# A change to a kernel

A Trainium2 kernel in raw Bass. Each change is traced through the code before it is run; then its result is given, and at the end why.

## The inputs

The reference program's inputs, by name, type and shape:

~~~text
x: float32 [1, 128, 128]
ctx_1024: float32 [1, 2048, 128]
mask_Bx1x1xS2_if1: int32 [1, 1, 1, 2048]
L0_xattn_w_sim: float32 [384]
L0_xattn_b_sim: float32 [1]
L0_xattn_W_qv: float32 [512, 128]
L0_xattn_b_qv: float32 [128]
L0_attn_Wq: float32 [128, 128]
L0_attn_bq: float32 [128]
L0_attn_Wk: float32 [128, 128]
L0_attn_bk: float32 [128]
L0_attn_Wv: float32 [128, 128]
L0_attn_bv: float32 [128]
L0_attn_Wo: float32 [128, 128]
L0_attn_bo: float32 [128]
L0_ffn_q_w: float32 [128, 128]
L0_ffn_q_b: float32 [128]
L0_ffn_k_w: float32 [128, 64]
L0_ffn_k_b: float32 [64]
L0_ffn_v_w: float32 [128, 64]
L0_ffn_v_b: float32 [64]
L0_ffn_o_w: float32 [128, 128]
L0_ffn_o_b: float32 [128]
L0_ffn_router_w: float32 [128, 8]
L0_ffn_router_b: float32 [8]
L0_ffn_w1: float32 [8, 128, 256]
L0_ffn_b1: float32 [8, 256]
L0_ffn_w2: float32 [8, 256, 128]
L0_ffn_b2: float32 [8, 128]
L1_xattn_Wq: float32 [128, 128]
L1_xattn_bq: float32 [128]
L1_xattn_Wk: float32 [128, 128]
L1_xattn_bk: float32 [128]
L1_xattn_Wv: float32 [128, 128]
L1_xattn_bv: float32 [128]
L1_xattn_Wo: float32 [128, 128]
L1_xattn_bo: float32 [128]
L1_attn_qkv_weight: float32 [384, 128]
L1_attn_proj_weight: float32 [128, 128]
L1_attn_proj_bias: float32 [128]
L1_ffn_q_nw: float32 [255, 128]
L1_ffn_q_nb: float32 [255]
L1_ffn_q_w1: float32 [256, 128, 16]
L1_ffn_q_b1: float32 [256, 16]
L1_ffn_q_w2: float32 [256, 16, 128]
L1_ffn_q_b2: float32 [256, 128]
L1_ffn_k_nw: float32 [255, 128]
L1_ffn_k_nb: float32 [255]
L1_ffn_k_w1: float32 [256, 128, 16]
L1_ffn_k_b1: float32 [256, 16]
L1_ffn_k_w2: float32 [256, 16, 128]
L1_ffn_k_b2: float32 [256, 128]
L1_ffn_v_nw: float32 [255, 128]
L1_ffn_v_nb: float32 [255]
L1_ffn_v_w1: float32 [256, 128, 16]
L1_ffn_v_b1: float32 [256, 16]
L1_ffn_v_w2: float32 [256, 16, 128]
L1_ffn_v_b2: float32 [256, 128]
L1_ffn_f_nw: float32 [255, 128]
L1_ffn_f_nb: float32 [255]
L1_ffn_f_w1: float32 [256, 128, 16]
L1_ffn_f_b1: float32 [256, 16]
L1_ffn_f_w2: float32 [256, 16, 128]
L1_ffn_f_b2: float32 [256, 128]
L2_xattn_W_q: float32 [128, 128]
L2_xattn_W_k: float32 [128, 128]
L2_xattn_W_v: float32 [128, 128]
L2_xattn_W_o: float32 [128, 128]
L2_xattn_b_o: float32 [128]
L2_attn_Wqkv: float32 [384, 128]
L2_attn_Wout: float32 [128, 128]
L2_attn_Wpos: float32 [16, 4]
L2_attn_coeffs: float32 [4, 101]
L2_ffn_ln1_scale: float32 [128]
L2_ffn_ln1_bias: float32 [128]
L2_ffn_w_qkv: float32 [128, 384]
L2_ffn_b_qkv: float32 [384]
L2_ffn_w_attnproj: float32 [128, 128]
L2_ffn_b_attnproj: float32 [128]
L2_ffn_ln2_scale: float32 [128]
L2_ffn_ln2_bias: float32 [128]
L2_ffn_w_gate: float32 [128, 8]
L2_ffn_b_gate: float32 [8]
L2_ffn_w_fc: float32 [8, 128, 512]
L2_ffn_b_fc: float32 [8, 512]
L2_ffn_w_fcproj: float32 [8, 512, 128]
L2_ffn_b_fcproj: float32 [8, 128]
L3_xattn_w_kv: float32 [128, 2048]
L3_xattn_w_q: float32 [128, 1024]
L3_xattn_w_out1: float32 [1024, 128]
L3_xattn_w_out2: float32 [128, 128]
L3_xattn_gamma: float32 [128]
L3_attn_Wq: float32 [128, 128]
L3_attn_Wk: float32 [128, 128]
L3_attn_Wv: float32 [128, 128]
L3_attn_Wm1: float32 [32, 128]
L3_attn_bm1: float32 [32]
L3_attn_Wm2: float32 [16, 32]
L3_attn_bm2: float32 [16]
L3_attn_Wproj: float32 [128, 128]
L3_attn_Wfc: float32 [512, 128]
L3_attn_Wcp: float32 [128, 512]
L3_ffn_conf_w: float32 [8, 128]
L3_ffn_conf_b: float32 [8]
L3_ffn_gate_w: float32 [8, 512, 128]
L3_ffn_up_w: float32 [8, 512, 128]
L3_ffn_down_w: float32 [8, 128, 512]
L3_ffn_wealth: float32 [8]
~~~

## The kernel

This version passes the check below. Parts that the changes do not touch are left out, as marked.

~~~python
from contextlib import ExitStack
import numpy as np
import concourse.bass as bass
from concourse import mybir
F32 = mybir.dt.float32
BF16 = mybir.dt.bfloat16
F32R = mybir.dt.float32r
I32 = mybir.dt.int32
ALU = mybir.AluOpType
ACT = mybir.ActivationFunctionType
AX = mybir.AxisListType
P = 128
CTX = 2048
KT_N = CTX // P
BANK = 512
NB = CTX // BANK
H = 16
# ... lines 18 to 20 left out
DEPTH = 8
# ... lines 22 to 65 left out
STAGES = ("l0x", "l0a", "l0f", "l1x", "l1a", "l1f", "l2x", "l2a", "l2f", "l3x", "l3a", "l3f")
# ... lines 67 to 70 left out
        self.sem, self.order, self.value, self.taken = sem, [], {}, 0
    def plan(self, *names):
        for n in names:
            assert n not in self.value, n
            self.order.append(n)
            self.value[n] = len(self.order)
    def at(self, name):
        return self.value[name]
    def now(self, name):
        assert self.order[self.taken] == name, (self.order[self.taken], name)
        self.taken += 1
        return 1
def build(nc, dram, out, scratch):
    ctx = ExitStack()
    with ctx:
# ... lines 86 to 89 left out
        ps = ctx.enter_context(nc.psum_tensor("banks", [P, 8, BANK], F32))
# ... lines 91 to 100 left out
        probs = sb("probs", [P, 2, CTX])
        probsT_at = -(-nc.sbuf_base // 32) * 32
        probsT = sb("probsT", [P, 4, BANK])
        xs = sb("xs", [P, 2, P])
        xb = sb("xb", [P, P])
        xn = sb("xn", [P, P])
        xnT = sb("xnT", [P, P])
        tA = sb("tA", [P, P])
        tB = sb("tB", [P, P])
        tC = sb("tC", [P, P])
        tD = sb("tD", [P, P])
        tE = sb("tE", [P, P])
        tF = sb("tF", [P, P])
        tG = sb("tG", [P, P])
        st = sb("st", [P, 6])
        mv = sb("mv", [P, 4])
        half = sb("half", [P, 2])
        one = sb("one", [P, P])
# ... lines 119 to 147 left out
        at = {}
# ... lines 149 to 187 left out
        T, V, A, G = (Steps(sem(n)) for n in ("tensor_steps", "vector_steps", "scalar_steps", "gpsimd_steps"))
        PS, PU, PV, PX = (Steps(sem(n)) for n in ("peak_scores", "turned_scores", "weighed_units", "turned_shifts"))
        VM, VL, VQ, VO = (Steps(sem(n)) for n in ("peaks_found", "quad_peaks", "shifts_placed", "quads_taken"))
        GX, AP_ = (Steps(sem(n)) for n in ("shifts_split", "units_weighted"))
# ... lines 192 to 200 left out
        def vl(dve, ins):
            linked["v"] += 1
            ins.then_inc(v_link, 1)
            dve.wait_ge(v_link, linked["v"])
# ... lines 205 to 218 left out
        def mm(o, lhsT, rhs, start=True, stop=True):
            return nc.tensor.matmul(o, lhsT, rhs, start=start, stop=stop)
# ... lines 221 to 224 left out
        x_at = {n: i % 2 for i, n in enumerate(STAGES)}
# ... lines 226 to 236 left out
        def load(name, dst, src):
            load_n[name] = load_n.get(name, 0) + 16
            nc.sync.dma_start(dst, src).then_inc(loads[name], 16)
# ... lines 240 to 244 left out
            load("first", tiles["first"][:, :], dram["first"])
# ... lines 246 to 277 left out
        def keep(n, bank):
            for _ in range(n):
                mm(ps[:, bank, 0:P], identb[:, :], identb[:, :])
# ... lines 281 to 285 left out
        def norm_vector(dve, tag, src, eps=EPS):
            vl(dve, nc.vector.bn_stats(st[:, :], src))
            vl(dve, nc.vector.bn_aggr(mv[:, 0:2], st[:, :]))
            nc.vector.tensor_scalar(mv[:, 2:3], mv[:, 1:2], eps, None, ALU.add).then_inc(V.sem, V.now(tag + ".var"))
            dve.wait_ge(G.sem, G.at(tag + ".rstd"))
            nc.vector.tensor_scalar(xn[:, :], src, mv[:, 0:1], mv[:, 3:4], ALU.subtract,
                                    ALU.mult).then_inc(V.sem, V.now(tag + ".xn"))
        def norm_gpsimd(pool, tag):
            pool.wait_ge(V.sem, V.at(tag + ".var"))
            nc.gpsimd.tensor_tensor(mv[:, 3:4], mv[:, 2:3], half[:, 0:1], ALU.pow).then_inc(G.sem, G.now(tag + ".rstd"))
        def turn_plan(tag):
            T.plan(tag + ".turned")
            V.plan(tag + ".T")
        def turn_tensor(pe, tag, src, ready, bank=7, n=P):
            pe.wait_ge(V.sem, V.at(ready))
            tr(ps[0:n, bank, 0:P], src, P).then_inc(T.sem, T.now(tag + ".turned"))
        def turn_vector(dve, tag, dst, bank=7, n=P):
            dve.wait_ge(T.sem, T.at(tag + ".turned"))
            nc.vector.tensor_copy(dst[0:n, :], ps[0:n, bank, 0:P]).then_inc(V.sem, V.now(tag + ".T"))
# ... lines 305 to 314 left out
        def end_vector(dve, tag, src, base, ready):
            dve.wait_ge(T.sem, T.at(ready))
            nc.vector.tensor_tensor(xs[:, 1 - x_at[tag], :], src, base, ALU.add).then_inc(V.sem, V.now(tag + ".x"))
# ... lines 318 to 392 left out
        def evacuate(eng, tag, g, c):
# ... lines 394 to 396 left out
            if c < SCALAR_TURNS:
                nc.scalar.copy(probsT[:, c, :], ps[:, 5 + c % 2, :]).then_inc(A.sem, A.now((tag, "e", g, c)))
            else:
                nc.vector.tensor_copy(probsT[:, c, :], ps[:, 5 + c % 2, :]).then_inc(V.sem, V.now((tag, "e", g, c)))
        def ctx_vector(dve, tag, nh, scale, between=None):
            def largest(h):
# ... lines 403 to 407 left out
                nc.vector.tensor_scalar(nmax[:, h:h + 1], small[:, 4:5], scale, None, ALU.mult).then_inc(
# ... lines 409 to 417 left out
        def ctx_scalar(act, tag, nh, scale):
            for g in range(nh):
# ... lines 420 to 422 left out
                for b in QUARTERS:
                    nc.scalar.activation(probs[:, g % 2, b * BANK:(b + 1) * BANK], ring(g, b), ACT.Exp,
                                         bias=nmax[:, g:g + 1], scale=scale,
# ... lines 426 to 442 left out
        def heads_tensor(pe, tag, base, q, k, wv):
# ... lines 444 to 447 left out
            mm(ps[:, 6, 0:P], xnT[:, :], wv).then_inc(T.sem, T.now(tag + ".v"))
# ... lines 449 to 453 left out
        def self_tensor(pe, tag, first=None):
# ... lines 455 to 487 left out
        def self_vector(dve, tag, scale):
            for g in range(4):
# ... lines 490 to 492 left out
                if g % 2:
                    vl(dve, nc.vector.tensor_reduce(m4, s, AX.X, ALU.max))
                    nc.vector.tensor_scalar(m4, m4, -scale, None, ALU.mult).then_inc(V.sem, V.now((tag, "sub", g)))
# ... lines 496 to 504 left out
            nc.vector.tensor_copy(probs[:, 1, 0:BANK], U).then_inc(V.sem, V.now(tag + ".gathered"))
            dve.wait_ge(T.sem, T.at(tag + ".fold"))
            vl(dve, nc.vector.reciprocal(tA[:, :], ps[:, 5, 0:P]))
            nc.vector.tensor_tensor(tB[:, :], ps[:, 4, 0:P], tA[:, :], ALU.mult).then_inc(V.sem, V.now(tag + ".o"))
        def self_scalar(act, tag, scale):
            for g in range(4):
                act.wait_ge(V.sem, V.at((tag, "sub", g)))
                p = probs[:, 1, g * BANK:(g + 1) * BANK]
                if g % 2:
                    for j in range(4):
                        h = 4 * g + j
                        m = nc.scalar.activation(probs[:, 1, h * P:(h + 1) * P], ps[:, g, j * P:(j + 1) * P], ACT.Exp,
                                                 scale=scale, bias=nmax[:, h:h + 1])
# ... lines 518 to 520 left out
            for g in (1, 3):
                act.wait_ge(T.sem, T.at((tag, "t", g)))
                nc.scalar.copy(probsT[:, g, :], ps[:, 4 + g % 2, :]).then_inc(A.sem, A.now((tag, "e", g)))
        def queries_scalar(act, tag, which, scale=1.0):
            act.wait_ge(T.sem, T.at(tag + ".q"))
            if which is None:
                nc.scalar.activation(probs[:, 0, 0:BANK], ps[:, 4, :], ACT.Copy, scale=scale).then_inc(
# ... lines 528 to 530 left out
            for t in range(4):
                m = nc.scalar.activation(qT4[:, t, :], ps[:, 4, t * P:(t + 1) * P], ACT.Identity,
                                         bias=spread_bias[:, which, t:t + 1])
# ... lines 534 to 540 left out
            vl(dve, nc.vector.tensor_tensor(small2[:, :], small2[:, :], at["before"], ALU.mult))
# ... lines 542 to 582 left out
        def moe_scalar(act, tag, func, bias):
            for g in range(tag_groups[tag]):
# ... lines 585 to 590 left out
                else:
                    if g >= 2:
                        act.wait_ge(T.sem, T.at((tag, "o", g - 2)))
                    for j in range(4):
                        m = nc.scalar.activation(probs[:, 1, o + j * P:o + (j + 1) * P], ps[:, g % 2, j * P:(j + 1) * P],
                                                 func, bias=bias[:, 4 * g + j:4 * g + j + 1])
# ... lines 597 to 647 left out
        def l0x():
# ... lines 649 to 670 left out
            def _(pe):
# ... lines 672 to 695 left out
                mm(ps[:, 0, 128:129], tC[0:1, :], one[0:1, 0:1]).then_inc(T.sem, T.now("l0x.batt"))
# ... lines 697 to 701 left out
                mm(ps[:, 5, 0:P], tB[:, :], ident).then_inc(T.sem, T.now("l0x.rd"))
# ... lines 703 to 746 left out
            def _(act):
                act.wait_ge(G.sem, G.at("const"))
                for t in range(4):
                    nc.scalar.copy(keys_r["l1x"][96:128, t, :].rearrange("p (a b) -> p a b", b=P),
                                   bc(one[96:128, :], 1, [32, KT_N, P])).then_inc(A.sem, A.now(("shown", t)))
# ... lines 752 to 756 left out
            def _(pool):
# ... lines 758 to 803 left out
                m.then_inc(G.sem, G.now("wide"))
        def l0a():
# ... lines 806 to 821 left out
            def _(pe):
# ... lines 823 to 830 left out
                mm(ps[:, 5, 300:301], one[96:97, :], seen[96:97, 1:2]).then_inc(T.sem, T.now("mask.any"))
# ... lines 832 to 838 left out
                mm(ps[:, 0, 0:P], tB[:, :], tC[:, :]).then_inc(T.sem, T.now("l0a.kv"))
# ... lines 840 to 842 left out
                pe.wait_ge(V.sem, V.at("l0a.kv"))
                mm(ps[:, 4, 0:P], tD[:, :], tE[:, :]).then_inc(T.sem, T.now("l0a.c"))
                keep(4, 6)
                pe.wait_ge(V.sem, V.at("l0a.c"))
                mm(ps[:, 6, 0:P], tF[:, :], at["w_l0a_o"]).then_inc(T.sem, T.now("l0a.y"))
            def rotate(dve, src, bias, dst, name):
# ... lines 849 to 855 left out
                nc.vector.tensor_tensor(dst[:, :], dst[:, :], tF[:, :], ALU.add).then_inc(V.sem, V.now(name))
                dve.wait_ge(V.sem, V.at(name))
            @on("dve")
            def _(dve):
# ... lines 860 to 865 left out
                nc.vector.tensor_tensor(tC[:, :], ps[:, 4, 0:P], at["l0a_bv"], ALU.add).then_inc(V.sem, V.now("l0a.v"))
# ... lines 867 to 876 left out
                dve.wait_ge(T.sem, T.at("l0a.kv"))
                nc.vector.scalar_tensor_tensor(tD[:, :], ps[:, 0, 0:P], 1.0 / np.sqrt(8.0), at["bm8"], ALU.mult,
                                               ALU.mult).then_inc(V.sem, V.now("l0a.kv"))
                keys_vector(dve, "l1x", at["l1x_bk"], 2, 2, shared)
                dve.wait_ge(T.sem, T.at("l0a.c"))
                nc.vector.tensor_copy(tF[:, :], ps[:, 4, 0:P]).then_inc(V.sem, V.now("l0a.c"))
# ... lines 883 to 892 left out
        def l0f():
# ... lines 894 to 911 left out
            def _(pe):
                pe.wait_ge(G.sem, G.at("wide"))
# ... lines 914 to 925 left out
                mm(ps[:, 7, 0:P], tB[:, :], at["w_l0f_o"]).then_inc(T.sem, T.now("l0f.mla"))
# ... lines 927 to 934 left out
            def _(dve):
# ... lines 936 to 951 left out
                nc.vector.tensor_tensor(tC[:, :], ps[:, 7, 0:P], at["l0f_ob"], ALU.add).then_inc(V.sem, V.now("l0f.mla"))
# ... lines 953 to 985 left out
        def route_gpsimd(pool, tag):
            s = small4
            pool.wait_ge(V.sem, V.at(tag + ".rmax"))
            nc.gpsimd.tensor_tensor(s[:, 0:8], euler[:, :], s[:, 0:8], ALU.pow).then_inc(G.sem, G.now(tag + ".rexp"))
        def mix_vector(dve, tag, comb, base, biases=True):
# ... lines 991 to 996 left out
            for e in range(E):
                last = e == E - 1
                dst = xs[:, 1 - x_at[tag], :] if last else (tE, tF)[e % 2][:, :]
# ... lines 1000 to 1006 left out
        def keys_tensor(pe, tag, wk, b, bank):
            mm(ps[:, bank, :], wk, ctxT[:, b * BANK:(b + 1) * BANK]).then_inc(T.sem, T.now((tag, "kp", b)))
# ... lines 1009 to 1035 left out
        def value_scalar(act, tag, b, bank):
            act.wait_ge(T.sem, T.at((tag, "vp", b)))
            o = values_t[:, 4 * b * VW:4 * (b + 1) * VW].rearrange("p (u w) -> p u w", w=PW)
            nc.scalar.copy(o[:, :, 0:16], ps[:, bank, :].rearrange("p (u w) -> p u w", w=16)).then_inc(
# ... lines 1040 to 1043 left out
        def key_scalar(act, b):
# ... lines 1045 to 1047 left out
            nc.scalar.copy(keysT[:, c], ps[:, KEY_BANKS[b], :]).then_inc(A.sem, A.now(("l2x", "k", b)))
# ... lines 1049 to 1061 left out
        def cross(tag, before, w, scale, masked, q_bias, v_bias, o_bias, pack):
# ... lines 1063 to 1103 left out
            def _(pe):
# ... lines 1105 to 1227 left out
                mm(ps[:, 3, 0:P], tB[:, :], w("o")).then_inc(T.sem, T.now(tag + ".y"))
# ... lines 1229 to 1291 left out
            def _(act):
# ... lines 1293 to 1312 left out
                for u in range(last):
# ... lines 1314 to 1316 left out
                    nc.scalar.activation(probs[:, u % 8 // 4, u % 4 * BANK:(u % 4 + 1) * BANK], ps[:, 4 + u % 3, :], ACT.Exp,
                                         scale=seen[:, 0:1] if masked else scale).then_inc(AP_.sem, AP_.now((tag, u)))
# ... lines 1319 to 1337 left out
        def l1a():
# ... lines 1339 to 1350 left out
            def _(pe):
# ... lines 1352 to 1358 left out
                mm(ps[:, 2, 0:P], xnT[:, :], w[:, 2 * P:3 * P]).then_inc(T.sem, T.now("l1a.qkv"))
# ... lines 1360 to 1362 left out
                mm(ps[:, 4, 0:P], tB[:, :], one[:, :]).then_inc(T.sem, T.now("l1a.kv"))
                keep(7, 7)
                pe.wait_ge(V.sem, V.at("l1a.kv"))
                mm(ps[:, 5, 0:P], tA[:, :], tD[:, :])
                mm(ps[:, 6, 0:P], tA[:, :], tE[:, :]).then_inc(T.sem, T.now("l1a.num"))
# ... lines 1368 to 1373 left out
            def _(dve):
# ... lines 1375 to 1379 left out
                nc.vector.tensor_scalar(tC[:, :], ps[:, 2, 0:P], 0.0, None, ALU.max).then_inc(V.sem, V.now("l1a.qkv"))
                dve.wait_ge(T.sem, T.at("l1a.kv"))
                nc.vector.tensor_tensor(tD[:, :], ps[:, 3, 0:P], at["bm4"], ALU.mult)
                nc.vector.tensor_tensor(tE[:, :], ps[:, 4, 0:P], at["bm4"], ALU.mult).then_inc(V.sem, V.now("l1a.kv"))
# ... lines 1384 to 1386 left out
                nc.vector.tensor_tensor(tF[:, :], ps[:, 5, 0:P], tF[:, :], ALU.mult).then_inc(V.sem, V.now("l1a.o"))
# ... lines 1388 to 1514 left out
        def walk_vector(dve, first, count, name, place=0):
# ... lines 1516 to 1524 left out
            for d in range(1, DEPTH):
                w = 2 ** d
                dst = paths[:, 0:count, :] if d == DEPTH - 1 else \
# ... lines 1528 to 1540 left out
            if first:
                nc.vector.tensor_scalar(leaf_no[:, 4 + first:4 + first + count], at_leaf, 2.0, None, ALU.mult).then_inc(
                    V.sem, V.now(name + ".even"))
                nc.vector.tensor_scalar(leaf_no[:, 8 + first:8 + first + count], at_leaf, 2.0, 1.0, ALU.mult, ALU.add)
            nc.vector.tensor_copy(leaf_no[:, first:first + count], at_leaf).then_inc(V.sem, V.now(name))
        def logits(j):
            return ps[:, 1 + j, 0:NODES]
        def l1f():
# ... lines 1549 to 1572 left out
            turn_plan("l1f.y")
# ... lines 1574 to 1581 left out
            def _(pe):
# ... lines 1583 to 1588 left out
                turn_tensor(pe, "l1f.xh", tA[:, :], "l1f.xh")
                loaded(pe, "node")
                pe.wait_ge(V.sem, V.at("l1f.xh.T"))
                mm(logits(0), xnT[:, :], nodew[:, 0:NODES]).then_inc(T.sem, T.now("l1f.nodeq"))
                for j in range(1, 3):
                    m = mm(logits(j), xnT[:, :], nodew[:, j * NODES:(j + 1) * NODES])
# ... lines 1595 to 1598 left out
                mm(ps[:, 0, 0:P], tC[:, :], tD[:, :]).then_inc(T.sem, T.now("l1f.s"))
                keep(14, 2)
                pe.wait_ge(A.sem, A.at("l1f.p"))
                tr(ps[:, 7, 0:P], tF[:, :]).then_inc(T.sem, T.now("l1f.p.turned"))
                tree_tensor(pe, "v")
                pe.wait_ge(V.sem, V.at("l1f.v"))
                mm(ps[:, 1, 0:P], tG[:, :], tE[:, :]).then_inc(T.sem, T.now("l1f.av"))
                keep(6, 2)
                turn_tensor(pe, "l1f.y", tB[:, :], "l1f.y", 7)
                keep(6, 2)
                pe.wait_ge(V.sem, V.at("l1f.y.T"))
                mm(logits(0), xnT[:, :], nodew[:, 3 * NODES:4 * NODES]).then_inc(T.sem, T.now("l1f.nodef"))
# ... lines 1611 to 1614 left out
            def _(dve):
                dve.wait_ge(V.sem, V.at("l1a.x"))
                norm_vector(dve, "l1f", xs[:, x_at[tag], :])
                dve.wait_ge(V.sem, V.at("l1f.xn"))
                vl(dve, nc.vector.bn_stats(st[:, :], xn[:, :]))
                vl(dve, nc.vector.bn_aggr(mv[:, 0:2], st[:, :]))
                nc.vector.tensor_scalar(mv[:, 2:3], mv[:, 1:2], P / (P - 1.0), None,
                                        ALU.mult).then_inc(V.sem, V.now("l1f.sd"))
                dve.wait_ge(G.sem, G.at("l1f.sd"))
                nc.vector.tensor_scalar(mv[:, 2:3], mv[:, 3:4], 1e-5, None, ALU.add).then_inc(V.sem, V.now("l1f.xx"))
                dve.wait_ge(G.sem, G.at("l1f.xx"))
                nc.vector.tensor_scalar(tA[:, :], xn[:, :], mv[:, 0:1], mv[:, 3:4], ALU.subtract,
                                        ALU.mult).then_inc(V.sem, V.now("l1f.xh"))
                turn_vector(dve, "l1f.xh", xnT)
# ... lines 1629 to 1634 left out
                for n in "qk":
                    tree_hidden(dve, n, tA[:, :])
                    tree_products(dve, n)
                tree_hidden(dve, "v", tA[:, :])
                dve.wait_ge(T.sem, T.at("l1f.s"))
                vl(dve, nc.vector.tensor_reduce(s[:, 0:1], ps[:, 0, 0:P], AX.X, ALU.max))
                nc.vector.tensor_scalar(s[:, 1:2], s[:, 0:1], -1.0 / np.sqrt(float(P)), None,
# ... lines 1642 to 1644 left out
                turn_vector(dve, "l1f.p", tG, 7)
                dve.wait_ge(A.sem, A.at("l1f.p"))
                vl(dve, nc.vector.reciprocal(s[:, 3:4], s[:, 2:3]))
                dve.wait_ge(T.sem, T.at(("o", "v")))
                nc.vector.tensor_tensor(tE[:, :], ps[:, 6, 0:P], tree_bias("v"), ALU.add).then_inc(
                    V.sem, V.now("l1f.v"))
                dve.wait_ge(T.sem, T.at("l1f.av"))
                nc.vector.scalar_tensor_tensor(tB[:, :], ps[:, 1, 0:P], s[:, 3:4], tA[:, :], ALU.mult,
                                               ALU.add).then_inc(V.sem, V.now("l1f.y"))
                turn_vector(dve, "l1f.y", xnT, 7)
                vl(dve, nc.vector.tensor_tensor(xb[:, :], xs[:, x_at[tag], :], tB[:, :], ALU.add))
                dve.wait_ge(T.sem, T.at("l1f.nodef"))
                walk_vector(dve, 3, 1, "l1f.pathf")
                tree_hidden(dve, "f", tB[:, :], True)
                loaded(dve, "leaf2_f")
                vl(dve, nc.vector.tensor_tensor(xb[:, :], xb[:, :], tree_bias("f"), ALU.add))
                dve.wait_ge(A.sem, A.at(("hf", "f")))
                tree_chain(dve, "f", xb[:, :])
                end_vector(dve, tag, ps[:, 7, 0:P], xb[:, :], ("o", "f"))
            @on("act")
            def _(act):
                tree_scalar(act, "q", 8, LW)
                act.wait_ge(T.sem, T.at(("o", "q")))
                nc.scalar.copy(tC[:, :], ps[:, 4, 0:P]).then_inc(A.sem, A.now("l1f.q"))
                tree_scalar(act, "k", 4, LW)
                act.wait_ge(T.sem, T.at(("o", "k")))
                nc.scalar.copy(tD[:, :], ps[:, 5, 0:P]).then_inc(A.sem, A.now("l1f.k"))
                tree_scalar(act, "v", CHAIN, CHAIN + 2)
                act.wait_ge(V.sem, V.at("l1f.m"))
                nc.scalar.activation(tF[:, :], ps[:, 0, 0:P], ACT.Exp, bias=s[:, 1:2], scale=float(1.0 / np.sqrt(P)),
# ... lines 1675 to 1679 left out
            def _(pool):
                norm_gpsimd(pool, "l1f")
                pool.wait_ge(V.sem, V.at("l1f.sd"))
                nc.gpsimd.tensor_tensor(mv[:, 3:4], mv[:, 2:3], half[:, 1:2], ALU.pow).then_inc(G.sem, G.now("l1f.sd"))
                pool.wait_ge(V.sem, V.at("l1f.xx"))
                nc.gpsimd.tensor_tensor(mv[:, 3:4], mv[:, 2:3], half[:, 0:1], ALU.pow).then_inc(G.sem, G.now("l1f.xx"))
# ... lines 1686 to 1698 left out
        def l2a():
# ... lines 1700 to 1709 left out
            def _(pe):
                loaded(pe, "bias")
                def bias(g):
                    mm(ps[:, g, :], at["flip"], biases[:, g * BANK:(g + 1) * BANK], True, False)
                bias(0)
                bias(1)
# ... lines 1716 to 1719 left out
                bias(2)
                bias(3)
                self_tensor(pe, tag, True)
                pe.wait_ge(V.sem, V.at("l2a.o"))
                mm(ps[:, 7, 0:P], tB[:, :], at["w_b.l2a_o"]).then_inc(T.sem, T.now("l2a.y"))
            @on("dve")
            def _(dve):
# ... lines 1727 to 1735 left out
                end_vector(dve, tag, ps[:, 7, 0:P], xs[:, x_at[tag], :], "l2a.y")
            @on("act")
            def _(act):
                queries_scalar(act, tag, None, float(8 ** -0.5))
# ... lines 1740 to 1747 left out
        def l2f():
# ... lines 1749 to 1754 left out
            turn_plan("l2f1.h")
# ... lines 1756 to 1763 left out
            turn_plan("l2f2.h")
# ... lines 1765 to 1775 left out
            def _(pe):
# ... lines 1777 to 1787 left out
                turn_tensor(pe, "l2f1.h", tA[:, :], "l2f1.h", 3)
# ... lines 1789 to 1795 left out
                mm(ps[:, 7, 0:P], tB[:, :], at["w_b.l2f_p"]).then_inc(T.sem, T.now("l2f.ap"))
# ... lines 1797 to 1799 left out
                turn_tensor(pe, "l2f2.h", tB[:, :], "l2f2.h", 6)
                keep(6, 0)
                pe.wait_ge(V.sem, V.at("l2f2.h.T"))
                mm(ps[:, 7, 0:E], xnT[:, :], at["w_b.l2f_g"]).then_inc(T.sem, T.now("l2f.route"))
# ... lines 1804 to 1807 left out
                moe_tensor(pe, tag, at["w_l2f.w1"], None, at["w_l2f.w2"], xnT[:, :], 4, rank)
                pe.wait_ge(V.sem, V.at("l2f.eo"))
                for e in range(E):
                    pe.wait_ge(V.sem, V.at(("l2f.perm", e)))
                    m = mm(ps[:, 6, 0:P], perm[:, e * P:(e + 1) * P], probs[:, 0, e * P:(e + 1) * P], e == 0, e == E - 1)
                m.then_inc(T.sem, T.now("l2f.y"))
            def affine(dve, ready, name, dst, scale, bias):
                dve.wait_ge(V.sem, V.at(ready))
                vl(dve, nc.vector.tensor_tensor(dst[:, :], xn[:, :], scale, ALU.mult))
                nc.vector.tensor_tensor(dst[:, :], dst[:, :], bias, ALU.add).then_inc(V.sem, V.now(name))
            @on("dve")
            def _(dve):
                dve.wait_ge(V.sem, V.at("l2a.x"))
                norm_vector(dve, "l2f", xs[:, x_at[tag], :])
                dve.wait_ge(V.sem, V.at("l2f.xn"))
                vl(dve, nc.vector.tensor_copy(tE[:, :], xn[:, :]))
                norm_vector(dve, "l2f1", tE[:, :])
                nc.vector.tensor_tensor(xb[:, :], tE[:, :], at["l2f_ap"], ALU.add)
                affine(dve, "l2f1.xn", "l2f1.h", tA, at["ln1_s"], at["ln1_b"])
                turn_vector(dve, "l2f1.h", xnT, 3)
# ... lines 1828 to 1835 left out
                self_vector(dve, tag, float(8 ** -0.5))
                dve.wait_ge(T.sem, T.at("l2f.ap"))
                nc.vector.tensor_tensor(tG[:, :], ps[:, 7, 0:P], xb[:, :], ALU.add).then_inc(V.sem, V.now("l2f.x1"))
                dve.wait_ge(V.sem, V.at("l2f.x1"))
                norm_vector(dve, "l2f2", tG[:, :])
                nc.vector.tensor_tensor(xb[:, :], xs[:, x_at[tag], :], tG[:, :], ALU.add)
                affine(dve, "l2f2.xn", "l2f2.h", tB, at["ln2_s"], at["ln2_b"])
                turn_vector(dve, "l2f2.h", xnT, 6)
# ... lines 1844 to 1854 left out
                nc.vector.tensor_tensor(probs[:, 0, 0:BANK], ps[:, 4, :], b2rows[:, 0:BANK], ALU.add)
                nc.vector.tensor_tensor(probs[:, 0, BANK:2 * BANK], ps[:, 5, :], b2rows[:, BANK:],
                                        ALU.add).then_inc(V.sem, V.now("l2f.eo"))
                end_vector(dve, tag, ps[:, 6, 0:P], xb[:, :], "l2f.y")
            @on("act")
            def _(act):
                act.wait_ge(T.sem, T.at("l3x.vo"))
                w4 = w_vo.rearrange("p (c s n) -> p c s n", s=2, n=P)
                for i in range(2):
                    m = nc.scalar.copy(w4[:, :, i, :], ps[:, 4 + 2 * i:6 + 2 * i, :].rearrange("p a (b n) -> p (a b) n", n=P))
                m.then_inc(A.sem, A.now("l3x.vo"))
                queries_scalar(act, tag, 2)
                self_scalar(act, tag, float(8 ** -0.5))
# ... lines 1868 to 1880 left out
        def l3x():
# ... lines 1882 to 1886 left out
            G.plan("l3a.wide")
# ... lines 1888 to 1925 left out
            turn_plan("l3x.1")
# ... lines 1927 to 1949 left out
            def high(act, k):
                act.wait_ge(T.sem, T.at(("l3x.qk", k)))
                for i in range(2):
                    m = nc.scalar.copy(of_group(query_r[:, :], k, i), queries(k, i))
# ... lines 1954 to 1970 left out
            def _(pe):
# ... lines 1972 to 1975 left out
                for k in range(3):
                    for c in range(*groups[k]):
                        m = mm(product(c), at["w_b.l3x_q"][:, c * P:(c + 1) * P], xnT[:, :])
# ... lines 1979 to 1986 left out
                def score(h, b):
                    hi, lo = query_r[:, h * P:(h + 1) * P], query_lo[:, h * P:(h + 1) * P]
                    c = slice(b * BANK, (b + 1) * BANK)
# ... lines 1990 to 1992 left out
                def scores(h, half):
                    if h:
                        pe.wait_ge(A.sem, A.at((tag, "x", h - 1, half)))
                    for b in (2 * half, 2 * half + 1):
                        m = score(h, b)
                    m.then_inc(T.sem, T.now((tag, "s", h, half)))
                def turn(g, c):
# ... lines 2000 to 2005 left out
                    for j in range(4):
                        m = tr(ps[:, 4 + c % 2, j * P:(j + 1) * P], probs[:, g % 2, (4 * c + j) * P:(4 * c + j + 1) * P])
# ... lines 2008 to 2059 left out
                turn_tensor(pe, "l3x.1", tA[:, :], "l3x.1", 4)
                keep(6, 0)
                pe.wait_ge(V.sem, V.at("l3x.1.T"))
                mm(ps[:, 5, 0:P], tB[:, :], at["w_b.l3x_o2"]).then_inc(T.sem, T.now("l3x.2"))
            @on("dve")
            def _(dve):
# ... lines 2066 to 2076 left out
                def largest(h, half):
                    dve.wait_ge(T.sem, T.at((tag, "s", h, half)))
                    return nc.vector.tensor_reduce(small[:, half:half + 1], ps[:, 2 * half:2 * half + 2, :], AX.XY, ALU.max)
# ... lines 2080 to 2091 left out
                def add(p):
                    two = slice(2 * p, 2 * p + 2)
                    vl(dve, nc.vector.tensor_tensor(small3[:, two], wsum[:, 0, two], wsum[:, 1, two], ALU.add))
                    vl(dve, nc.vector.reciprocal(small2[:, two], small3[:, two]))
                    for i in range(2):
# ... lines 2097 to 2099 left out
                        if g:
                            dve.wait_ge(V.sem, V.at((tag, "a", g - 1)))
                            m = nc.vector.scalar_tensor_tensor(tF[:, :], o, small2[:, g:g + 1], tF[:, :], ALU.mult, ALU.add)
                        else:
                            m = nc.vector.tensor_scalar(tF[:, :], o, small2[:, g:g + 1], None, ALU.mult)
# ... lines 2105 to 2127 left out
                nc.vector.tensor_scalar(tA[:, :], tF[:, :], 0.0, None, ALU.max).then_inc(V.sem, V.now("l3x.1"))
                turn_vector(dve, "l3x.1", tB, 4)
                dve.wait_ge(T.sem, T.at("l3x.2"))
                nc.vector.tensor_copy(tC[:, :], ps[:, 5, 0:P]).then_inc(V.sem, V.now("l3x.2"))
                dve.wait_ge(V.sem, V.at("l3x.2"))
                norm_vector(dve, "l3xo", tC[:, :])
                dve.wait_ge(V.sem, V.at("l3xo.xn"))
                vl(dve, nc.vector.tensor_tensor(tD[:, :], xn[:, :], at["l3x_g"], ALU.mult))
                nc.vector.tensor_tensor(xs[:, 1 - x_at[tag], :], tD[:, :], xs[:, x_at[tag], :], ALU.add).then_inc(
                    V.sem, V.now("l3x.x"))
            @on("act")
            def _(act):
# ... lines 2140 to 2142 left out
                def weight(g, half):
                    if half == 0:
# ... lines 2145 to 2147 left out
                    o = half * 2 * BANK
                    nc.scalar.activation(probs[:, g % 2, o:o + 2 * BANK],
                                         ps[:, 2 * half:2 * half + 2, :].rearrange("p a b -> p (a b)"), ACT.Exp,
                                         bias=nmax[:, g:g + 1], scale=0.125,
                                         accum_out=wsum[:, half, g:g + 1]).then_inc(A.sem, A.now((tag, "x", g, half)))
                def evict(g, c):
# ... lines 2154 to 2156 left out
                    nc.scalar.copy(sides(g, c, weights_hi), ps[:, 4 + c % 2, :].rearrange(
                        "p (a b) -> p a b", a=4)).then_inc(A.sem, A.now((tag, "e", g, c)))
                weight(0, 0)
                weight(0, 1)
                high(act, 2)
                for g in range(H):
                    evict(g, 0)
                    evict(g, 1)
                    if g % 2 or g == 0:
                        evict(g, 2)
                        evict(g, 3)
                        if g + 1 < H:
                            weight(g + 1, 0)
                            weight(g + 1, 1)
                    else:
                        weight(g + 1, 0)
                        evict(g, 2)
                        evict(g, 3)
                        weight(g + 1, 1)
            @on("pool")
            def _(pool):
                norm_gpsimd(pool, tag)
                loaded(pool, "w_c")
                pool.wait_ge(V.sem, V.at(("l3x.q", 0)))
                for name, dst in (("k", keysT[:, 0:8 * P]), ("q", shared[:, 8 * P:])):
                    nc.gpsimd.tensor_copy(dst.rearrange("p (a b) -> p a b", b=8), bc(at["w_c." + name], 2, [P, P, 8]))
                for h in range(H):
                    m = nc.gpsimd.tensor_copy(
                        keysT[:, 8 * P + 64 * h:8 * P + 64 * h + 64].rearrange("p (a b) -> p a b", a=8),
                        bc(at["w_c.v"][:, 8 * h:8 * h + 8], 1, [P, 8, 8]))
                m.then_inc(G.sem, G.now("l3a.wide"))
                norm_gpsimd(pool, "l3xo")
        def l3a():
            tag = "l3a"
# ... lines 2191 to 2211 stand in the diff
            n8 = 8 * P
# ... lines 2213 to 2219 stand in the diff
                pe.wait_ge(V.sem, V.at("l3x.x"))
                keep(18, 0)
                pe.wait_ge(V.sem, V.at("l3a.var"))
                keep(11, 0)
                start_tensor(pe, tag)
                keep(6, 0)
                pe.wait_ge(V.sem, V.at("l3a.xn.T"))
# ... lines 2227 to 2266 stand in the diff
                dve.wait_ge(V.sem, V.at("l3x.x"))
                start_vector(dve, tag, None)
                dve.wait_ge(T.sem, T.at("l3a.m1"))
                nc.vector.tensor_scalar(tA[0:32, :], ps[0:32, 6, 0:P], at["l3a_bm1"][0:32, :], 0.0, ALU.add,
                                        ALU.max).then_inc(V.sem, V.now("l3a.m1"))
                nc.vector.tensor_scalar(s[0:H, 0:1], at["l3a_bm2"][0:H, :], -1.0, None,
                                        ALU.mult).then_inc(V.sem, V.now("l3a.nb"))
# ... lines 2274 to 2326 stand in the diff
            T.plan("l3f.conf")
            V.plan("l3f.conf")
            A.plan("l3f.conf")
            V.plan("l3f.bm")
            A.plan("l3f.w")
            V.plan(*((tag, "g", g) for g in range(tag_groups[tag])), "l3f.comb")
            moe_plan(tag)
            V.plan("l3f.x")
            s = small4
            @on("pe")
            def _(pe):
                keep(16, 1)
                start_tensor(pe, tag)
                pe.wait_ge(V.sem, V.at("l3f.xn.T"))
                mm(ps[:, 7, 0:E], xnT[:, :], at["w_c.conf"]).then_inc(T.sem, T.now("l3f.conf"))
                loaded(pe, "w_l3f")
                loaded(pe, "w_l3d")
                moe_tensor(pe, tag, at["w_l3f.gate"], at["w_l3f.up"], at["w_l3d.down"], xnT[:, :], 4)
            @on("dve")
            def _(dve):
                dve.wait_ge(V.sem, V.at("l3a.x"))
                start_vector(dve, tag, None)
                dve.wait_ge(T.sem, T.at("l3f.conf"))
                nc.vector.tensor_tensor(s[:, 0:8], ps[:, 7, 0:E], at["conf_b"], ALU.add).then_inc(V.sem, V.now("l3f.conf"))
                dve.wait_ge(A.sem, A.at("l3f.conf"))
                vl(dve, nc.vector.tensor_scalar(s[:, 8:16], s[:, 8:16], 1.0, None, ALU.add))
                vl(dve, nc.vector.reciprocal(s[:, 8:16], s[:, 8:16]))
                vl(dve, nc.vector.tensor_tensor(s[:, 16:24], s[:, 8:16], at["wealth"], ALU.mult))
                nc.vector.tensor_reduce(s[:, 40:41], s[:, 16:24], AX.X, ALU.max, negate=True).then_inc(V.sem, V.now("l3f.bm"))
                gate_vector(dve, tag, 0)
                gate_vector(dve, tag, 1)
                top2(dve, s[:, 16:24], s[:, 24:32])
# ... lines 2359 to 2363 left out
                vl(dve, nc.vector.reciprocal(s[:, 42:43], s[:, 41:42]))
# ... lines 2365 to 2367 left out
                mix_vector(dve, tag, s[:, 48:56], xs[:, x_at[tag], :], False)
            @on("act")
            def _(act):
                act.wait_ge(V.sem, V.at("l3f.conf"))
                nc.scalar.activation(s[:, 8:16], s[:, 0:8], ACT.Exp, scale=-1.0).then_inc(A.sem, A.now("l3f.conf"))
                act.wait_ge(V.sem, V.at("l3f.bm"))
                nc.scalar.activation(s[:, 0:8], s[:, 16:24], ACT.Exp, bias=s[:, 40:41]).then_inc(A.sem, A.now("l3f.w"))
# ... lines 2375 to 2385 left out
        qT4 = probs[:, 0, 0:BANK].rearrange("p (t n) -> p t n", n=P)
        kT4 = probs[:, 0, BANK:2 * BANK].rearrange("p (t n) -> p t n", n=P)
        WIDE = P + 24
        wide_q, wide_k = (sbq[:, i * WIDE:(i + 1) * WIDE] for i in range(2))
# ... lines 2390 to 2394 left out
        cross("l1x", "l0f.x", lambda n: at["w_l1x_" + n], float(1.0 / np.sqrt(P)), True, at["l1x_bq"], at["l1x_bv"],
# ... lines 2396 to 2398 left out
        cross("l2x", "l1f.x", lambda n: at["w_b.l2x_" + n], float(1.0 / np.sqrt(8.0)), False, None, None,
# ... lines 2400 to 2406 left out
        def _(sp):
            sp.wait_ge(V.sem, V.at("l3f.x"))
            nc.sync.dma_start(out, xs[:, 1 - x_at["l3f"], :]).then_inc(stored, 16)
# ... lines 2410 to 2431 left out
def constants():
    i = np.arange(P)
    f = np.float32
# ... lines 2435 to 2447 left out
    c["before"] = np.tile((e[None, :] < e[:, None]).reshape(1, E * E), (P, 1))
# ... lines 2449 to 2464 left out
    return {name: np.concatenate([c[n].astype(f).reshape(P, w) for n, w in pack], axis=1)
            for name, pack in (("first", FIRST), ("const", CONST))}
def packed(inputs):
# ... lines 2468 to 2478 left out
        return np.ascontiguousarray(np.concatenate(got, axis=1))
# ... lines 2480 to 2483 left out
        return np.concatenate([m, np.zeros_like(m)], axis=2).reshape(-1, P)
# ... lines 2485 to 2521 left out
    d["w_c"] = side([a["L3_attn_Wq"].T, a["L3_attn_Wk"].T, a["L3_attn_Wv"].T, a["L3_attn_Wm1"].T,
# ... lines 2523 to 2544 left out
~~~

## The check

Each version is built for the chip and then run in the instruction-level simulator with its race detector on. The run must end, and the outputs must be finite and agree with the reference within bounds. A version can fail by a data race, a semaphore race, a deadlock, NaN or inf, wrong values, a read of memory that it has not written, or a refusal by the build. The simulator fills memory that was never written with NaN and refuses most reads of bytes that still belong to an earlier tile. The race detector takes semaphore waits and drains, with what follows from them, as order. Queue order serves between TensorE's matmuls and transposes, except in the row-tile case below; on another engine it does not order a compute instruction's write after an earlier compute instruction's read, whatever the distance. It also counts as data races, when nothing orders them, two engines on one PSUM bank and 32-partition quadrant, reads included; two matmuls from different row tiles of one tiling mode into one bank and quadrant; and two Pool instructions in which different Q7 cores both read or both write the same 16 partitions, the cores being counted from each operand's start partition. A wait on an engine's compute instruction covers its earlier compute instructions. Most reads of SBUF or PSUM bytes last written under another tensor's name are refused, padding included.

## Change 1, to the kernel above

~~~diff
--- before.py
+++ after.py
@@ -2191,21 +2191,18 @@
             V.plan("l3a.var", "l3a.xn")
             turn_plan("l3a.xn")
             T.plan("l3a.m1")
-            V.plan("l3a.m1")
-            T.plan("l3a.z", "l3a.kvq")
-            V.plan("l3a.nb")
-            A.plan("l3a.z", "l3a.k", "l3a.q")
-            V.plan("l3a.s", "l3a.kv")
-            T.plan("l3a.s")
-            V.plan(("l3a.st", 0), ("l3a.st", 1))
+            V.plan("l3a.m1", "l3a.nb")
+            T.plan(("l3a.k", 0), "l3a.z", ("l3a.v", 0), ("l3a.q", 0), ("l3a.s", 0), ("l3a.s", 1), ("l3a.k", 1),
+                   ("l3a.v", 1), ("l3a.q", 1))
+            A.plan("l3a.z", ("l3a.k", 0), ("l3a.d", 0), ("l3a.d", 1), ("l3a.q", 0), ("l3a.k", 1), ("l3a.q", 1),
+                   ("l3a.fc", 0), ("l3a.fc", 1))
+            V.plan("l3a.s", ("l3a.st", 0), ("l3a.st", 1))
             T.plan("l3a.y")
             V.plan("l3a.y")
-            T.plan("l3a.p")
-            V.plan("l3a.ss")
-            V.plan("l3a.yn")
-            turn_plan("l3a.yn")
-            T.plan("l3a.fc")
-            V.plan("l3a.fc")
+            T.plan("l3a.pT", "l3a.p")
+            V.plan("l3a.pT")
+            T.plan(("l3a.fc", 0), ("l3a.fc", 1))
+            V.plan(("l3a.fc", 0), ("l3a.fc", 1))
             T.plan("l3a.cp")
             V.plan("l3a.x")
             s = small4
@@ -2213,7 +2210,7 @@
             kx, qx, st8, dx = (probs[:, 0, 0:n8], probs[:, 0, n8:], probs[:, 1, 0:n8], probs[:, 1, n8:])
             ux = sbq[:, 0:n8]
             wide_k, wide_v, wide_q = keysT[:, 0:n8], keysT[:, n8:], shared[:, n8:]
-            G.plan("l3a.rstd", "l3a.sel", "l3a.rs")
+            G.plan("l3a.rstd", "l3a.sel")
             @on("pe")
             def _(pe):
                 keep(40, 0)
@@ -2227,40 +2224,47 @@
                 loaded(pe, "w_c")
                 pe.wait_ge(G.sem, G.at("l3a.wide"))
                 mm(ps[0:32, 6, 0:P], at["w_c.m1"], xnT[:, :]).then_inc(T.sem, T.now("l3a.m1"))
-                for j in range(8):
-                    o, b = (j % 4) * P, j // 4
-                    mm(ps[:, b, o:o + P], wide_k[:, j * P:(j + 1) * P], xnT[:, :])
-                    mm(ps[:, 2 + b, o:o + P], wide_v[:, j * P:(j + 1) * P], xnT[:, :])
-                    m = mm(ps[:, 4 + b, o:o + P], wide_q[:, j * P:(j + 1) * P], xnT[:, :])
-                    if j == 1:
-                        pe.wait_ge(V.sem, V.at("l3a.m1"))
-                        mm(ps[0:H, 7, 0:P], at["w_c.m2"][0:32, :], tA[0:32, :]).then_inc(T.sem, T.now("l3a.z"))
-                m.then_inc(T.sem, T.now("l3a.kvq"))
+                def project(h, first, wide, name):
+                    for j in range(4 * h, 4 * h + 4):
+                        m = mm(ps[:, first + h, (j % 4) * P:(j % 4 + 1) * P], wide[:, j * P:(j + 1) * P], xnT[:, :])
+                    m.then_inc(T.sem, T.now((name, h)))
+                project(0, 0, wide_k, "l3a.k")
+                pe.wait_ge(V.sem, V.at("l3a.m1"))
+                mm(ps[0:H, 7, 0:P], at["w_c.m2"][0:32, :], tA[0:32, :]).then_inc(T.sem, T.now("l3a.z"))
+                project(0, 2, wide_v, "l3a.v")
+                project(0, 4, wide_q, "l3a.q")
                 pe.wait_ge(V.sem, V.at("l3a.s"))
                 pe.wait_ge(G.sem, G.at("l3a.sel"))
                 for j in range(8):
                     m = mm(ps[:, 6 + j // 4, (j % 4) * P:(j % 4 + 1) * P],
                            probsT[0:H, j // 4, (j % 4) * P:(j % 4 + 1) * P], tC[0:H, :])
-                m.then_inc(T.sem, T.now("l3a.s"))
-                pe.wait_ge(A.sem, A.at("l3a.k"))
-                keep(92, 1)
+                    if j % 4 == 3:
+                        m.then_inc(T.sem, T.now(("l3a.s", j // 4)))
+                project(1, 0, wide_k, "l3a.k")
+                project(1, 2, wide_v, "l3a.v")
+                project(1, 4, wide_q, "l3a.q")
                 for j in range(8):
+                    if j == 4:
+                        pe.wait_ge(A.sem, A.at(("l3a.k", 1)))
+                        keep(30, 1)
                     if j % 4 == 0:
                         pe.wait_ge(V.sem, V.at(("l3a.st", j // 4)))
                     m = mm(ps[:, 0, 0:P], at["gather"][:, 112 - 16 * j:240 - 16 * j], st8[:, j * P:(j + 1) * P], j == 0, j == 7)
                 m.then_inc(T.sem, T.now("l3a.y"))
+                keep(4, 1)
                 pe.wait_ge(V.sem, V.at("l3a.y"))
+                mm(ps[:, 5, 0:P], at["w_c.p"], tB[:, :]).then_inc(T.sem, T.now("l3a.pT"))
                 mm(ps[:, 4, 0:P], tB[:, :], at["w_c.p"]).then_inc(T.sem, T.now("l3a.p"))
-                keep(14, 1)
-                turn_tensor(pe, "l3a.yn", tE[:, :], "l3a.yn", 5)
-                pe.wait_ge(V.sem, V.at("l3a.yn.T"))
+                keep(4, 1)
+                pe.wait_ge(V.sem, V.at("l3a.pT"))
                 for c in range(4):
-                    m = mm(ps[:, 6, c * P:(c + 1) * P], at["w_c.fc"][:, c * P:(c + 1) * P], tF[:, :])
-                m.then_inc(T.sem, T.now("l3a.fc"))
-                keep(11, 1)
-                pe.wait_ge(V.sem, V.at("l3a.fc"))
+                    m = mm(ps[:, 6 + c // 2, c % 2 * P:(c % 2 + 1) * P], at["w_c.fc"][:, c * P:(c + 1) * P], tF[:, :])
+                    if c % 2:
+                        m.then_inc(T.sem, T.now(("l3a.fc", c // 2)))
+                keep(8, 1)
                 for c in range(4):
-                    m = mm(ps[:, 7, 0:P], probs[:, 0, c * P:(c + 1) * P], at["w_c.cp"][:, c * P:(c + 1) * P], c == 0, c == 3)
+                    pe.wait_ge(V.sem, V.at(("l3a.fc", c // 2)))
+                    m = mm(ps[:, 3, 0:P], probs[:, 0, c * P:(c + 1) * P], at["w_c.cp"][:, c * P:(c + 1) * P], c == 0, c == 3)
                 m.then_inc(T.sem, T.now("l3a.cp"))
             @on("dve")
             def _(dve):
@@ -2274,53 +2278,64 @@
                 dve.wait_ge(A.sem, A.at("l3a.z"))
                 vl(dve, nc.vector.tensor_scalar(tD[0:H, :], tB[0:H, :], 1.0, None, ALU.add))
                 nc.vector.reciprocal(tC[0:H, :], tD[0:H, :]).then_inc(V.sem, V.now("l3a.s"))
-                dve.wait_ge(A.sem, A.at("l3a.k"))
-                kv = ps[:, 2:4, :].rearrange("p a b -> p (a b)")
-                sp8 = ps[:, 6:8, :].rearrange("p a b -> p (a b)")
-                nc.vector.tensor_tensor(ux, kx, kv, ALU.mult).then_inc(V.sem, V.now("l3a.kv"))
-                dve.wait_ge(V.sem, V.at("l3a.kv"))
-                dve.wait_ge(T.sem, T.at("l3a.s"))
-                nc.vector.tensor_tensor(ux, ux, sp8, ALU.mult)
-                vl(dve, nc.vector.tensor_scalar(dx, sp8, -1.0, 1.0, ALU.mult, ALU.add))
-                vl(dve, nc.vector.memset(dx.rearrange("p (j t) -> p j t", t=P)[:, :, 0:1], 0.0))
-                vl(dve, nc.vector.tensor_tensor_scan(st8, dx, ux, 0.0, ALU.mult, ALU.add))
-                dve.wait_ge(A.sem, A.at("l3a.q"))
-                for i in range(2):
-                    c = slice(i * BANK, (i + 1) * BANK)
-                    nc.vector.tensor_tensor(st8[:, c], st8[:, c], qx[:, c], ALU.mult).then_inc(V.sem, V.now(("l3a.st", i)))
+                for h in range(2):
+                    c = slice(h * BANK, (h + 1) * BANK)
+                    dve.wait_ge(A.sem, A.at(("l3a.k", h)))
+                    dve.wait_ge(T.sem, T.at(("l3a.v", h)))
+                    vl(dve, nc.vector.tensor_tensor(ux[:, c], kx[:, c], ps[:, 2 + h, :], ALU.mult))
+                    dve.wait_ge(T.sem, T.at(("l3a.s", h)))
+                    dve.wait_ge(A.sem, A.at(("l3a.d", h)))
+                    nc.vector.tensor_tensor(ux[:, c], ux[:, c], ps[:, 6 + h, :], ALU.mult)
+                    vl(dve, nc.vector.memset(dx[:, c].rearrange("p (j t) -> p j t", t=P)[:, :, 0:1], 0.0))
+                    vl(dve, nc.vector.tensor_tensor_scan(st8[:, c], dx[:, c], ux[:, c], 0.0, ALU.mult, ALU.add))
+                    dve.wait_ge(A.sem, A.at(("l3a.q", h)))
+                    nc.vector.tensor_tensor(st8[:, c], st8[:, c], qx[:, c], ALU.mult).then_inc(V.sem, V.now(("l3a.st", h)))
                 dve.wait_ge(T.sem, T.at("l3a.y"))
                 nc.vector.tensor_copy(tB[:, :], ps[:, 0, 0:P]).then_inc(V.sem, V.now("l3a.y"))
+                dve.wait_ge(T.sem, T.at("l3a.pT"))
+                nc.vector.tensor_copy(tF[:, :], ps[:, 5, 0:P]).then_inc(V.sem, V.now("l3a.pT"))
                 dve.wait_ge(T.sem, T.at("l3a.p"))
                 vl(dve, nc.vector.tensor_copy(tC[:, :], ps[:, 4, 0:P]))
                 vl(dve, nc.vector.tensor_tensor_reduce(tD[:, :], tC[:, :], tC[:, :], 1.0, 0.0, ALU.mult, ALU.add, s[:, 1:2]))
-                nc.vector.tensor_scalar(mv[:, 2:3], s[:, 1:2], 1.0 / P, float(np.finfo(np.float32).eps), ALU.mult,
-                                        ALU.add).then_inc(V.sem, V.now("l3a.ss"))
-                dve.wait_ge(G.sem, G.at("l3a.rs"))
-                nc.vector.tensor_scalar(tE[:, :], tC[:, :], mv[:, 3:4], None, ALU.mult).then_inc(V.sem, V.now("l3a.yn"))
-                nc.vector.tensor_tensor(xb[:, :], tC[:, :], xs[:, x_at[tag], :], ALU.add)
-                turn_vector(dve, "l3a.yn", tF, 5)
-                dve.wait_ge(T.sem, T.at("l3a.fc"))
-                vl(dve, nc.vector.tensor_scalar(probs[:, 0, BANK:2 * BANK], ps[:, 6, :], 0.0, None, ALU.max))
-                nc.vector.tensor_tensor(probs[:, 0, 0:BANK], probs[:, 0, BANK:2 * BANK], probs[:, 0, BANK:2 * BANK],
-                                        ALU.mult).then_inc(V.sem, V.now("l3a.fc"))
-                end_vector(dve, tag, ps[:, 7, 0:P], xb[:, :], "l3a.cp")
+                for h in range(2):
+                    dve.wait_ge(A.sem, A.at(("l3a.fc", h)))
+                    o = probs[:, 0, (2 * h + 4) * P:(2 * h + 6) * P]
+                    nc.vector.scalar_tensor_tensor(probs[:, 0, 2 * h * P:2 * (h + 1) * P], o, 0.0, o, ALU.max,
+                                                   ALU.mult).then_inc(V.sem, V.now(("l3a.fc", h)))
+                vl(dve, nc.vector.tensor_scalar(mv[:, 2:3], s[:, 1:2], 1.0 / P, float(np.finfo(np.float32).eps), ALU.mult,
+                                                ALU.add))
+                nc.vector.reciprocal(mv[:, 3:4], mv[:, 2:3])
+                vl(dve, nc.vector.tensor_tensor(xb[:, :], tC[:, :], xs[:, x_at[tag], :], ALU.add))
+                dve.wait_ge(T.sem, T.at("l3a.cp"))
+                nc.vector.scalar_tensor_tensor(xs[:, 1 - x_at[tag], :], ps[:, 3, 0:P], mv[:, 3:4], xb[:, :], ALU.mult,
+                                               ALU.add).then_inc(V.sem, V.now("l3a.x"))
             @on("act")
             def _(act):
                 act.wait_ge(T.sem, T.at("l3a.z"))
                 act.wait_ge(V.sem, V.at("l3a.nb"))
                 nc.scalar.activation(tB[0:H, :], ps[0:H, 7, 0:P], ACT.Exp, bias=s[0:H, 0:1],
                                      scale=-1.0).then_inc(A.sem, A.now("l3a.z"))
-                act.wait_ge(T.sem, T.at("l3a.kvq"))
-                nc.scalar.copy(kx, ps[:, 0:2, :].rearrange("p a b -> p (a b)")).then_inc(A.sem, A.now("l3a.k"))
-                nc.scalar.copy(qx, ps[:, 4:6, :].rearrange("p a b -> p (a b)")).then_inc(A.sem, A.now("l3a.q"))
+                def copy_half(dst, name, first, h):
+                    act.wait_ge(T.sem, T.at((name, h)))
+                    nc.scalar.copy(dst[:, h * BANK:(h + 1) * BANK], ps[:, first + h, :]).then_inc(A.sem, A.now((name, h)))
+                copy_half(kx, "l3a.k", 0, 0)
+                for h in range(2):
+                    act.wait_ge(T.sem, T.at(("l3a.s", h)))
+                    nc.scalar.activation(dx[:, h * BANK:(h + 1) * BANK], ps[:, 6 + h, :], ACT.Identity, bias=one[:, 0:1],
+                                         scale=-1.0).then_inc(A.sem, A.now(("l3a.d", h)))
+                copy_half(qx, "l3a.q", 4, 0)
+                copy_half(kx, "l3a.k", 0, 1)
+                copy_half(qx, "l3a.q", 4, 1)
+                for h in range(2):
+                    act.wait_ge(T.sem, T.at(("l3a.fc", h)))
+                    nc.scalar.copy(probs[:, 0, (2 * h + 4) * P:(2 * h + 6) * P], ps[:, 6 + h, 0:2 * P]).then_inc(
+                        A.sem, A.now(("l3a.fc", h)))
             @on("pool")
             def _(pool):
                 norm_gpsimd(pool, tag)
                 pool.wait_ge(V.sem, V.at("l3a.xn"))
                 nc.gpsimd.tensor_copy(probsT[0:H, 0:2, :].rearrange("p a (h n) -> p (a h) n", n=64),
                                       bc(ident[0:H, 0:H], 2, [H, H, 64])).then_inc(G.sem, G.now("l3a.sel"))
-                pool.wait_ge(V.sem, V.at("l3a.ss"))
-                nc.gpsimd.tensor_tensor(mv[:, 3:4], mv[:, 2:3], half[:, 0:1], ALU.pow).then_inc(G.sem, G.now("l3a.rs"))
         def l3f():
             tag = "l3f"
             start_plan(tag)
~~~

### Trace

1. Hunks in order.
 - Plans: the T, A and V names are split into halves; `l3a.ss`, `l3a.yn`, its turn and `l3a.rs` go; `l3a.d`, `l3a.pT` and halved `l3a.fc` come.
 - G plan: rstd and sel only.
 - PE: `project` fills banks 0/1 (k), 2/3 (v), 4/5 (q); scores go to 6/7, y to 0, pT to 5, p to 4, fc to 6/7, cp to 3; keeps use bank 1.
 - DVE: the scan runs in halves; `tF` holds pT; the squared relu comes from SBUF; the rms factor moves to the final add.
 - ACT: half copies, `dx` by Identity, fc copies into `probs[:, 0, 512:1024]`.
 - Pool: the pow is removed.

2. Do issue order and plans agree?
 - PE: m1, k0, z, v0, q0, s0, s1, k1, v1, q1, y, pT, p, fc0, fc1, cp. The T plan reads the same.
 - ACT: z, k0, d0, d1, q0, k1, q1, fc0, fc1. Same as the A plan.
 - DVE: m1, nb, s, st0, st1, y, pT, fc0, fc1, x. Same as the V plan.
 - Pool: rstd, sel. No `now` assertion can fire. Each semaphore keeps one incrementing engine.

3. Is there a cycle? PE needs V s, which needs A z, which needs T z, issued before that wait. ACT d0 and d1 need T s0 and s1, and q0 needs T q0; PE gives all three without waiting on ACT. ACT k1 and q1 need T k1 and q1, which PE issues before its wait on st0. DVE st0 needs k0, v0, s0, d0, q0. At j=4 PE waits A k1, free by then, and then st1, which needs k1, v1, s1, d1, q1. Later, pT and p are issued before the wait on V pT, and fc0/fc1 before the wait on V fc. All of it drains.

4. Banks 0 and 1. ACT copies bank 0 after T k0. PE next touches bank 0 with y at j=0, after V st0, and DVE waited A k0 before st0. `project(1, 0, ...)` writes bank 1; ACT reads it as k1. Can `keep(30, 1)` hit that read? `pe.wait_ge(A.sem, A.at(("l3a.k", 1)))` precedes it. Does that keep's start flag break the open sum in bank 0 (j 0..7)? The Trainium skill's PSUM page limits the cleared bits to the bank written, so bank 0 keeps its bits.

5. Banks 6 and 7. m1 in bank 6 is read by DVE before V s. z in bank 7 is read by ACT, and DVE waits A z before V s. PE waits V s before the scores. Score half 0 sets s0 at j=3, half 1 sets s1 at j=7. Do ACT and DVE read one bank together? ACT reads 6+h for d; DVE's product with `ps[:, 6 + h, :]` follows its wait on A d(h). ACT on bank 7 beside DVE on bank 6 is two banks. The fc matmuls rewrite 6 and 7 after V pT, which lies behind both readers. c=0,1 give bank 6 columns 0:128 and 128:256; c=2,3 give bank 7. ACT copies 0:256 of 6 while PE fills 7, so these do not meet.

6. Banks 2 to 5. v0 and v1 are read by DVE from 2 and 3, q0 and q1 by ACT from 4 and 5. pT in 5 and p in 4 follow V y, issued after DVE waited A q1. While DVE copies bank 5, PE writes bank 4. cp in bank 3 follows V fc0, beyond DVE's read of v1. Older l3x use of 4 and 5 ends before V l3x.x, which PE awaited.

7. SBUF in the scan. For h=0, c is 0:512; for h=1, 512:1024. `ux` first product is linked by `vl`, then multiplied in place with no link. Is the scan's read of `ux` ordered? The linked memset follows, and its wait covers the earlier instruction, so yes. `dx` columns are written by ACT, awaited, zeroed at columns 0, 128, 256, 384 of the half, then scanned. The scan restarts at column 512, where `dx` is zero in any case, so the split changes no value. ACT's first write of `dx` follows T s0, after all of l3x's PE reads of `probs`. The st8 product reads the linked scan result and awaited `qx`.

8. `dx` value: Identity(-1·s + 1) = 1 - s. `one` comes from the same `sb` call form as `mv`, the bias is a [P,1] operand, and ACT waited G const in l0x. The fill of `one` is in left-out lines; its use as a summing operand and as the `shown` rows is consistent with ones. A PSUM source is legal for ScalarE.

9. Tail operands. p = tB.T·Wp; `mm(ps[:, 5, 0:P], at["w_c.p"], tB[:, :])` gives Wp.T·tB, its transpose. `tF` thus holds unnormalised p transposed, written by DVE before V pT. fc gives units by tokens. ACT writes `probs[:, 0, 512:768]` and `[768:1024]`, old kx half 1, whose DVE read was linked long before V pT. DVE writes 0:256 and 256:512 as max(o,0)·o, disjoint from the inputs. cp at c=0,1 waits fc0 and at c=2,3 waits fc1.

10. Does dropping the early normalisation change the result? With r the inverse root, relu(r·a)² = r²·relu(a)², r is per token, and tokens are the output partitions of cp. r² = 1/(ss/P+eps), which is the new reciprocal with no pow. The final line gives cp·r² + (p + xs), matching the old residual. Both inputs of that line from memory are one PSUM and one SBUF tensor, which is legal.

11. Links in the tail. The removed Pool round trip carried order for `mv[:, 3:4]`. `mv[:, 2:3]` is now linked, then the reciprocal is unlinked. Can the last instruction read it stale as a pointer scalar, a case the Trainium skill's VectorE page warns of? The linked `xb` add comes between, and the wait on it covers the reciprocal. `s[:, 1:2]` is written by a linked reduce. `tC` and `tD` overwrite rows read by PE and DVE before T p or a link.

12. Hand-over to l3f. Its keep in bank 1 has no open reader. Its turn may take bank 7, last read by ACT fc1; DVE waited that before V fc1, and PE waited V fc1. Pool's next write of `mv[:, 3:4]` follows V l3f.var, later than V l3a.x. Reuse of `tF` by DVE follows T cp, after the fc matmuls.

13. Forecast: no fault stands. The riskiest new access is the unlinked reciprocal into `mv[:, 3:4]` used as a scalar by the last add; the `vl` around the `xb` add closes it. Next is the keep in bank 1 beside ACT's copy, closed by the A k1 wait. What is left is the unseen fill and type of `one`. The version should pass.

Verdict before the run: it passes the check (chance of passing: 90 in 100).

### Result

The version passed the check. It also gave the right result on a Trainium2 chip.

## Why change 1 passed

A near version failed with a data race:

~~~text
PsumBankConflict: PSUM bank conflict (core 0): Activation READ(banks) and the earlier DVE READ(banks) both use PSUM bank 6, partitions 0-31, and nothing orders them: the earlier instruction is DVE instruction #755 and engine Activation is only synchronized with DVE instructions through #753.
Prior Instruction I-5452 : DVE TensorTensor wait:S[tensor_steps]>=309 out=[dt.float32@sbq_set:[[2048, 128], [1, 512]]] in=[dt.float32@sbq_set:[[2048, 128], [1, 512]], dt.float32@banks_set+3072:[[4096, 128], [1, 512]]] op=AluOpType.mult 
[cut]
~~~

From that version to this one:

~~~diff
--- before.py
+++ after.py
@@ -2285,6 +2285,6 @@
                     vl(dve, nc.vector.tensor_tensor(ux[:, c], kx[:, c], ps[:, 2 + h, :], ALU.mult))
                     dve.wait_ge(T.sem, T.at(("l3a.s", h)))
+                    dve.wait_ge(A.sem, A.at(("l3a.d", h)))
                     nc.vector.tensor_tensor(ux[:, c], ux[:, c], ps[:, 6 + h, :], ALU.mult)
-                    dve.wait_ge(A.sem, A.at(("l3a.d", h)))
                     vl(dve, nc.vector.memset(dx[:, c].rearrange("p (j t) -> p j t", t=P)[:, :, 0:1], 0.0))
                     vl(dve, nc.vector.tensor_tensor_scan(st8[:, c], dx[:, c], ux[:, c], 0.0, ALU.mult, ALU.add))
~~~

The riskiest place is the score banks, 6 and 7, which two engines now read. After `("l3a.s", h)`, ScalarE computes `dx` from `ps[:, 6 + h, :]`, and VectorE multiplies `ux[:, c]` by the same bank. Both wait on the same tensor step, and that step does not order them with each other.

The line that does is `dve.wait_ge(A.sem, A.at(("l3a.d", h)))`, placed before the product. ScalarE's read must complete before VectorE's starts, for bank 6 at h=0 and bank 7 at h=1.

The near version had the same wait one line later, after the product. It still protected `dx` for the memset and scan, but no longer the bank. The message names that pair: an Activation READ and the earlier DVE TensorTensor, DVE instruction #755, which waits only on `tensor_steps` and reads the bank, with Activation synchronized with DVE only through #753.

The deciding rule is stated by the message and by the Trainium skill's PSUM page: two engines on one bank and quadrant must be ordered, reads included. That page measured ScalarE and VectorE reads colliding on trn2, mostly with wrong data. The near version on a chip: not run. The passing version gave the right result there.

The trace in hindsight. The forecast was right. Step 5 decided it: it asked whether ACT and DVE read one bank together and closed that with the wait on `("l3a.d", h)` before the product, the very order that the near version lacks. Step 11 also holds: the `vl` around the `xb` add covers the unlinked reciprocal. Step 8 inferred the fill of `one` from its uses, and step 12 took bank 7 for the turn in l3f, because both sets of lines are left out. The pass and the right chip result settle the doubt about `one`; the turn's bank is still unprinted, although the run reported no conflict there.

To carry over. When a change gives a second engine a read of a PSUM bank that another engine already reads, check that the wait between them stands before the second read itself, and not merely before the use of the first engine's output.
